# A change to a kernel

A Trainium2 kernel in raw Bass. Each change is traced through the code before it is run; then its result is given, and at the end why.

## The inputs

From the reference program:

~~~python
kernel_name = 'mk_recurrent_d2_jaxref_r8_048c99'
~~~

The reference program's inputs, by name, type and shape:

~~~text
L0_attn_x: float32 [8, 256, 256]
L0_attn_Wq: float32 [256, 256]
L0_attn_bq: float32 [256]
L0_attn_Wk: float32 [256, 256]
L0_attn_bk: float32 [256]
L0_attn_Wv: float32 [256, 256]
L0_attn_bv: float32 [256]
L0_attn_Wo: float32 [256, 256]
L0_attn_bo: float32 [256]
L0_ffn_router_weight: float32 [8, 256]
L0_ffn_gate_up_proj: float32 [8, 352, 256]
L0_ffn_down_proj: float32 [8, 256, 176]
L0_ffn_sh_gate_w: float32 [704, 256]
L0_ffn_sh_up_w: float32 [704, 256]
L0_ffn_sh_down_w: float32 [256, 704]
L0_ffn_shared_gate_w: float32 [1, 256]
L1_attn_w_qkv: float32 [256, 768]
L1_attn_b_qkv: float32 [768]
L1_attn_w_proj: float32 [256, 256]
L1_attn_b_proj: float32 [256]
L1_ffn_gate_w: float32 [16, 256]
L1_ffn_w1: bfloat16 [16, 176, 256]
L1_ffn_w2: bfloat16 [16, 256, 176]
L1_ffn_w3: bfloat16 [16, 176, 256]
L1_ffn_sw1: bfloat16 [352, 256]
L1_ffn_sw2: bfloat16 [256, 352]
L1_ffn_sw3: bfloat16 [352, 256]
~~~

## The kernel

This version passes the check below. Parts that the changes do not touch are left out, as marked.

~~~python
from contextlib import ExitStack
import concourse.bass as bass
from concourse import mybir
F32 = mybir.dt.float32
F32R = mybir.dt.float32r
BF16 = mybir.dt.bfloat16
F16 = mybir.dt.float16
U32 = mybir.dt.uint32
ALU = mybir.AluOpType
ACT = mybir.ActivationFunctionType
AX = mybir.AxisListType
ds = bass.ds
P = 128
D = 256
KT = D // P
SEQ = 256
CH = 512
TPC = CH // P
H, HD = 16, 16
VO = P + H // 2
EPS_LN, EPS_Z = 1e-5, 1e-6
E0, E1 = 8, 16
G0, G1 = E0 + 1, E1 + 1
PARTS = 3
WCOLS = 2 * KT * P + D
C_ID = 0
C_DCOL = C_ID + P
C_DROW = C_DCOL + SEQ // P
C_BD = C_DROW + SEQ
C_IOTA = C_BD + P
C_POS = C_IOTA + E1
C_SLOPE = C_POS + SEQ
C_EPS = C_SLOPE + H // 2
N_CF = C_EPS + 1
COUNT_BANK = (6, 3)
MAX_BANK, PROJECT_BANK, TAIL_BANK = 7, (3, 6), 3
EARLY_BANK = 7
EARLY = {13: 0, 14: 1, 15: 2, 16: 3}
BOUNDARY_BANK = {4: 0, 5: 1, 6: 2, 7: 6}
NSEQ = 8
SLOPE_ROW, MAX_ROW, ALL_ROWS, BLOCK_ROWS = 96, 99, 101, 109
INNER = 176
REST = slice(0, INNER - P)
REST_LOW = slice(64, 64 + INNER - P)
EXPERTS = (E0, E1)
ROWS = (E0 * INNER, E1 * INNER)
FULL = (ROWS[0] // P, ROWS[1] // P)
SHARED = (6, 3)
HALF = 64
UPPER = slice(HALF, P)
SLOTS = (2 * 2048 // P + E0 - 1, 2 * 2048 // P + E1 - 1)
PIECES = 6
XRING = 8
ROW = 264
UNUSED = 2 * 2048
YRING = 4
RETS = 8
ROUND = 8388608.0
def kv_bank(i, t):
    return 4 + 2 * t if i == 0 and t < 2 else 2 * (t % 2)
def after(n):
    return n + 1
def tile(L, n):
    return n + L * SLOTS[0]
def item(L, n):
    return n + L * 4 * SHARED[0]
def chunk(L, n):
    return n + L * 4
def half(L, n):
    return n + L * 8
def token(L, n):
    return n + L * 16
def once(L, n):
    return n + L
def landings(L, j, ring, total):
    return 16 * (j // ring + 1 + L * len(range(j % ring, total, ring)))
def projected(u):
    return 4 * (u // 2 + 2) + 2 * (u % 2) if u < 4 else None
def column(h):
    return 2 * (h % 8) + h // 8
def prime(eng, sems):
    for s in sems:
        eng.sem_inc(s, 1)
def n_tiles(rows):
    return -(-rows // P)
def two_block_kernel(nc, x_in, cf_in, cb_in, a0_in, c0_in, r0_in, w0_in, a1_in, c1_in, r1_in, w1_in, spread_in, out):
    NCH = x_in.shape[0] // CH
    NTOK = x_in.shape[0] // P
    NT = {0: w0_in.shape[0], 1: w1_in.shape[0]}
    MASKS = 2 * P
    VR = D + E1
    KVR = 2 * D + G0
    WO0 = 512 + KT * KVR
    WO1 = 1024 + KT * VR
    SMAX = max(SLOTS)
    slots_dram = [nc.dram_tensor(f"slots_{L}", (SLOTS[L] * P, (D, ROW)[L]), F32, kind="Internal").ap() for L in range(2)]
    parts_dram = nc.dram_tensor("projection_parts", (NCH, 2, 4, 2, HD, H, SEQ), BF16, kind="Internal").ap()
    slope_rows_dram = nc.dram_tensor("slope_rows", (MAX_ROW - SLOPE_ROW, H, SEQ), BF16, kind="Internal").ap()
    position_rows_dram = nc.dram_tensor("position_rows", (ALL_ROWS - SLOPE_ROW, H, SEQ), BF16, kind="Internal").ap()
    blocks_dram = nc.dram_tensor("block_rows", (2, BLOCK_ROWS - ALL_ROWS, SEQ), BF16, kind="Internal").ap()
    results_dram = nc.dram_tensor("results0", (SLOTS[0] * P, D), F32, kind="Internal").ap()
    returned_dram = nc.dram_tensor("results_by_token", (UNUSED + YRING * P, D), F32, kind="Internal").ap()
    with ExitStack() as ctx:
        def sb(name, shape, dt):
            return ctx.enter_context(nc.sbuf_tensor(name, shape, dt))
        def sem(name):
            return ctx.enter_context(nc.semaphore(name))
        def both(name):
            return sem(f"{name}_0"), sem(f"{name}_1")
        def ring(name, n):
            return [sem(f"{name}_{k}") for k in range(n)]
        PS = [ctx.enter_context(nc.psum_tensor(f"bank{b}", [P, 512], F32)) for b in range(8)]
# ... lines 113 to 120 left out
        xn_rows = sb("xn", [P, NTOK, ROW], F32)
        xn = xn_rows[:, :, 0:D]
# ... lines 123 to 160 left out
        def scope(outer):
            inner = ExitStack()
            return inner, lambda name, shape, dt: inner.enter_context(nc.sbuf_tensor(name, shape, dt))[:]
# ... lines 164 to 215 left out
        QS, KS = {}, {}
# ... lines 217 to 288 left out
        chosen_set, count_ps = sem("chosen"), sem("count_ps")
        slots_set, owners_set, scattered = sem("slots_set"), sem("owners_set"), both("rows_scattered")
        xg_landed, ys_stored = ring("slot_rows_landed", XRING), ring("result_rows_stored", YRING)
        rets_landed = ring("returned_rows_landed", RETS)
# ... lines 293 to 344 left out
        def piece_landed(n):
            return 16 * sum(len(piece(m)) for m in range(n % 2, n + 1, 2))
        def part_of(j, which):
            kind, half_ = j % 2, j % 4 // 2
            return parts[:, kind, 2 - which if kind else which, :, half_, :]
        def rest_of(j):
            return rest[1 if j < 4 else j % 2]
        def packed(k):
            return k % SHARED[0] == SHARED[0] - 1
        def gates_and_ups(a):
            return a[:, 0:2 * KT * P].rearrange("p (g k c) -> p k g c", g=2, k=KT)[:, :, :, 0:HALF]
        def side_by_side(a):
            return a[:, 0:KT * P].rearrange("p (k g c) -> p k g c", g=2, k=KT)
        def up_groups(k):
            return k - k // SHARED[0]
        def by_sequence(a):
            return a.rearrange("p (b n) -> p b n", b=2)
        @block.sync
        def _(sp):
            xv = x_in.rearrange("(t p) d -> p t d", p=P)
            def load_x(c, landed):
                sp.dma_start(x[:, c * TPC:(c + 1) * TPC, :], xv[:, c * TPC:(c + 1) * TPC, :]).then_inc(landed, 16)
# ... lines 367 to 386 left out
            def load_slots(L, j):
                sp.dma_start((xg, xg_rows)[L][:, j % XRING, :], slots_dram[L][j * P:(j + 1) * P, :])\
                  .then_inc(xg_landed[j % XRING], 16)
            def first_slots(L):
                sp.wait_ge(scattered[L], 16 * 2 * NTOK)
                for j in range(XRING):
                    load_slots(L, j)
# ... lines 394 to 425 left out
            def store_results(L, j):
                sp.wait_ge(ey_sb, tile(L, j + 1))
                sp.dma_start(results_dram[j * P:(j + 1) * P, :], ys[L][:, j % YRING, :])\
                  .then_inc(ys_stored[j % YRING], 16)
            def clear_slots(j):
                rows = slots_dram[1][j * P:(j + 1) * P, :]
                sp.dma_start(rows[:, 0:D], zrow[:]).then_inc(s_zeroed[1], 16)
                sp.dma_start(rows[:, D:ROW], unused_labels[:, j % YRING, :]).then_inc(s_zeroed[1], 16)
# ... lines 434 to 502 left out
            store_parts(1, 0)
            store_parts(1, 1)
            load_sequence(2)
            def load_gate_up(k):
                for g in range(2):
                    sp.dma_start(gu1[:, k, g, :].rearrange("p (n r) -> p n r", r=P),
                                 w1_in[0:FULL[1], :, (g * KT + k) * P:(g * KT + k + 1) * P].rearrange("n p r -> p n r"))\
                      .then_inc(s_gu, 16)
            load_sequence(3)
            for i in range(2, NCH):
                if i > 2:
                    load_sequence(2 * i - 1)
                store_parts(i, 0)
                store_parts(i, 1)
                load_sequence(2 * i)
                load_gate_up(i - 2)
            load_sequence(NSEQ - 1)
            w1_rows = w1_in.rearrange("n p c -> (n p) c")[0:ROWS[1], :].rearrange("(e i) c -> i e c", i=INNER)
            sp.wait_ge(st_ps, after(12 * (NSEQ - 2)))
            for n in range(4):
                e = slice(4 * n, 4 * n + 4)
                sp.dma_start(dn_stage[:, n, :, 0:D], w1_rows[0:P, e, 2 * KT * P:WCOLS]).then_inc(s_stage, 16)
                for rows in (REST, REST_LOW):
                    sp.dma_start(dn_stage[rows, n, :, D:2 * D], w1_rows[P:INNER, e, 2 * KT * P:WCOLS])\
                      .then_inc(s_stage, 16)
            first_slots(1)
            expert_rows(1)
            for n in range(YRING):
                sp.wait_ge(returned[n], 16 * len(range(n, SLOTS[1], YRING)))
            for c in range(NCH):
                for r in range(2):
                    row = r * NTOK * P + c * CH
                    sp.dma_start(rets1[:, TPC * c:TPC * c + TPC, r, :],
                                 returned_dram[row:row + CH, :].rearrange("(t p) d -> p t d", p=P))\
                      .then_inc(back_landed[c], 16)
            ov = out.rearrange("(n t p) d -> n p t d", p=P, t=2)
            for n in range(NTOK // 2):
                sp.wait_ge(x_done, half(1, n + 1))
                sp.dma_start(ov[n], x[:, 2 * n:2 * n + 2, :]).then_inc(s_out, 16)
            sp.wait_ge(s_out, 16 * NTOK // 2)
        @block.gpsimd
        def _(pool):
            pool.memset(zrow[:], 0.0).then_inc(s_zrow, 1)
            pool.memset(unused_labels[:], 0.0).then_inc(s_zrow, 1)
            pool.wait_ge(s_zrow, 2)
            pool.iota(unused_labels[:, :, 0].bitcast(U32), [[P, YRING]], base=UNUSED, channel_multiplier=1)\
                .then_inc(s_zrow, 1)
            pool.memset(labels, 0.0).then_inc(labels_set, 1)
            pool.memset(mneg[:], 0.0).then_inc(s_zero, 1)
            pool.memset(vo[:, :, :, P:VO], 1.0).then_inc(ones_set, 1)
            pool.memset(ones_t[:], 1.0).then_inc(consts_set, 1)
            pool.wait_ge(consts_set, 1)
            pool.affine_select(before_t[:], ones_t[:], [[1, P]], ALU.is_gt, 0.0, base=0, channel_multiplier=-1)\
                .then_inc(consts_set, 1)
            pool.memset(onesf[:], 1.0)
            pool.iota(counting[:], [[1, SMAX + 1]], base=0, channel_multiplier=0,
                      allow_small_or_imprecise_dtypes=True).then_inc(consts_set, 1)
            own_keys, later_keys = mT[0:BLOCK_ROWS - ALL_ROWS, :], mT[32:32 + BLOCK_ROWS - ALL_ROWS, :]
            pool.wait_ge(consts_set, 3)
            pool.memset(own_keys, 1.0).then_inc(rows_set, 1)
            pool.memset(later_keys, 0.0).then_inc(rows_set, 1)
            pool.wait_ge(rows_set, 1)
            pool.affine_select(own_keys, own_keys, [[1, SEQ]], ALU.is_ge, 0.0, base=0, channel_multiplier=-32)\
                .then_inc(rows_set, 1)
            pool.wait_ge(rows_set, 2)
            pool.affine_select(later_keys, later_keys, [[1, SEQ]], ALU.is_ge, -1e30, base=0, channel_multiplier=-32)\
                .then_inc(rows_set, 1)
            pool.wait_ge(rows_set, 4)
            pool.affine_select(own_keys, own_keys, [[-1, SEQ]], ALU.is_ge, 0.0, base=31, channel_multiplier=32)\
                .then_inc(rows_set, 1)
            def scatter_row(L, t, r):
                at = slot_of[:, r * NTOK + t:r * NTOK + t + 1]
                pool.indirect_dma_start(out=slots_dram[L], out_offset=bass.IndirectOffsetOnAxis(ap=at, axis=0),
                                        in_=(xn, xn_rows)[L][:, t, :], in_offset=None).then_inc(scattered[L], 16)
            def scatter(together):
                pool.wait_ge(slots_set, 1)
                pool.wait_ge(s_xn, NTOK)
                for n in range(2 * NTOK):
                    if n and n % together == 0:
                        pool.wait_ge(scattered[0], 16 * n)
                    scatter_row(0, n // 2, n % 2)
            def labels_of(r):
                if r:
                    pool.wait_ge(scattered[1], 16 * NTOK)
                else:
                    pool.wait_ge(slots_set, 2)
                    pool.wait_ge(s_xn, token(1, NTOK))
                    pool.wait_ge(s_zeroed[1], 32 * SLOTS[1])
                pool.wait_ge(labels_set, 2 * r + 1)
                pool.iota(labels[:, :, 0].bitcast(U32), [[P, NTOK]], base=r * NTOK * P,
                          channel_multiplier=1).then_inc(labels_set, 1)
                pool.wait_ge(labels_set, 2 * r + 2)
                pool.tensor_copy(labels[:, :, 1], share[:, :, r]).then_inc(labels_set, 1)
                pool.wait_ge(labels_set, 2 * r + 3)
            def scatter_two(n):
                if n % NTOK:
                    pool.wait_ge(scattered[1], 16 * n)
                else:
                    labels_of(n // NTOK)
                for k in (n, n + 1):
                    scatter_row(1, k % NTOK, k // NTOK)
            def zero_later_keys(bb, g):
                for part, (done, exps, queries_) in enumerate(((2, exps0, slice(0, P)), (3, exps1, slice(0, P)))):
                    pool.wait_ge(exd, after(12 * bb + 3 * g + done))
                    own = exps[:, g % 2, :, queries_]
                    pool.affine_select(own, own, [[0, 4], [1, P]], ALU.is_ge, 0.0, base=0, channel_multiplier=-1)\
                        .then_inc(exps_masked, 1)
            def low_part(j):
                pool.wait_ge(part_mid, after(j + 1))
                pool.wait_ge(part_low, after(j))
                if j == 6:
                    pool.wait_ge(x_done, 2 * NCH)
                if j == 4:
                    for t in range(NTOK - RETS, NTOK):
                        pool.wait_ge(rets_landed[t % RETS], 2 * landings(0, t, RETS, NTOK))
                pool.tensor_tensor(part_of(j, 2), by_sequence(rest_of(j)), part_of(j, 1), ALU.subtract)\
                    .then_inc(part_low, 1)
            def attention(u):
                for g in range(4):
                    zero_later_keys(u, g)
                    if u == 0 and g < 2:
                        low_part(6 + g)
                    if 3 <= u < 7:
                        scatter_two(2 * (4 * (u - 3) + g))
                    if u == NSEQ - 1 and g == 0:
                        pool.memset(dn1[1].bitcast(F32), 0.0).then_inc(dn_zero, 1)
            def gather(paced):
                for n in range(YRING):
                    pool.wait_ge(ys_stored[n], 16 * len(range(n, SLOTS[0], YRING)))
                for t in range(NTOK):
                    if t >= RETS:
                        pool.wait_ge(combined, t - RETS + 1)
                    if t and t % paced == 0:
                        pool.wait_ge(rets_landed[(t - 1) % RETS], 2 * landings(0, t - 1, RETS, NTOK))
                    for r in range(2):
                        at = slot_of[:, r * NTOK + t:r * NTOK + t + 1]
                        pool.indirect_dma_start(out=rets[0][:, t % RETS, r, :], out_offset=None, in_=results_dram,
                                                in_offset=bass.IndirectOffsetOnAxis(ap=at, axis=0))\
                            .then_inc(rets_landed[t % RETS], 16)
            pool.wait_ge(s_xn, NTOK)
            pool.memset(dnh0.bitcast(F32)[:, :, 1, :], 0.0).then_inc(s_zero, 1)
            pool.memset(dnl0.bitcast(F32)[:, :, 1, :], 0.0).then_inc(s_zero, 1)
            pool.wait_ge(s_zeroed[0], 16)
            scatter(8)
            pool.wait_ge(scattered[0], 16 * 2 * NTOK)
            pool.wait_ge(s_ps[0], 2 * NCH)
            pool.memset(hs0[:, :, INNER:D], 0.0).then_inc(pads_set, 1)
            pool.wait_ge(pads_set, 1)
            pool.wait_ge(biases_and_slopes_landed, 112)
            pool.memset(position_row[SLOPE_ROW:ALL_ROWS], 1.0).then_inc(rows_set, 1)
            pool.wait_ge(rows_set, 6)
            pool.tensor_copy(position_row[SLOPE_ROW:MAX_ROW], key_pos[SLOPE_ROW:MAX_ROW]).then_inc(rows_set, 1)
            pool.wait_ge(rows_set, 7)
            pool.wait_ge(slopes_set, 1)
            for a in range(2):
                ins = pool.tensor_copy(slope_row[SLOPE_ROW:MAX_ROW].rearrange("p (t r a) n -> p a t r n", r=2, a=2)[:, a],
                                       slopes[SLOPE_ROW:MAX_ROW, 5, :].rearrange("p (r a t) -> p a t r", r=2, a=2)[:, a]
                                       .unsqueeze(3).to_broadcast([3, H // 4, 2, 64]))
            ins.then_inc(rows_set, 1)
            pool.wait_ge(rows_set, 8)
            pool.wait_ge(s_a1, 16 * (4 + HD))
            for n in range(8):
                if n:
                    pool.wait_ge(columns_set, 2 * n)
                columns = a1[:, n * P:(n + 1) * P]
                pool.tensor_copy(by_head, columns).then_inc(columns_set, 1)
                pool.wait_ge(columns_set, 2 * n + 1)
                pool.tensor_copy(columns.rearrange("p (d h) -> p d h", d=HD),
                                 by_head.rearrange("p (h d) -> p d h", d=HD)).then_inc(columns_set, 1)
            pool.wait_ge(columns_set, 16)
            gather(4)
            pool.wait_ge(s_down, SHARED[0] * NCH)
            pool.memset(v1[:, :, :, HD:2 * HD], 1.0).then_inc(ones_set, 1)
            pool.wait_ge(ones_set, 2)
            low_part(4)
            low_part(5)
            for u in range(NSEQ):
                attention(u)
            pool.wait_ge(s_ps[1], after(NSEQ))
            pool.memset(hs1[:, :, INNER:D], 0.0).then_inc(pads_set, 1)
            for j in range(SLOTS[1]):
                pool.wait_ge(ey_sb, tile(1, j + 1))
                pool.indirect_dma_start(out=returned_dram,
                                        out_offset=bass.IndirectOffsetOnAxis(ap=return_rows[:, j % XRING, :], axis=0),
                                        in_=ys1[:, j % YRING, :], in_offset=None).then_inc(returned[j % YRING], 16)
        @block.tensor
        def _(pe):
            prime(pe, [s_ps[1], proj_ps, v_ps, sm_ps, mt_ps, st_ps, pv_ps, on_ps, at_ps])
            pe.wait_ge(s_cf, 16)
            def out_projection(L, bank, a, t0, w, acol):
                for t in range(2):
                    for m in range(2):
                        mm = pe.matmul(PS[bank][:, t * D:(t + 1) * D], a[:, m, (t0 + t) * P:(t0 + t + 1) * P],
                                       w[:, acol + m * D:acol + (m + 1) * D], start=(m == 0 and t == 0),
                                       stop=(m == 1), skip_group_check=True)
                mm.then_inc(s_ps[L], 1)
            def front(L, c, halves=range(KT)):
                banks = (6, 7) if L == 0 and c % 2 == 0 or L and c < 2 else (4, 5)
                if L and c == NCH - 1:
                    banks = (TAIL_BANK, TAIL_BANK)
                if 0 in halves and (L or c):
                    pe.wait_ge(s_xn, token(L, TPC * c + TPC))
                if L and c == 1:
                    pe.wait_ge(lg_read, c)
                    pe.wait_ge(part_rest, after(4))
                    pe.wait_ge(vbias_ready, 1)
                if L and c == 2:
                    pe.wait_ge(s_res, 2 * NCH)
                if L and c == NCH - 1 and 0 in halves:
                    pe.wait_ge(v_sb, after(1))
                    pe.wait_ge(lg_read, NCH - 1)
                for k in halves:
                    if L and c == NCH - 1 and k:
                        pe.wait_ge(xt_sb, half(1, 2 * c + 1))
                    elif L and c:
                        pe.wait_ge(xt_sb, half(L, 2 * c - 2 + k + 1))
                    elif c >= 2:
                        pe.wait_ge(xt_sb, half(L, 2 * c - 4 + k + 1))
                    for t in range(TPC):
                        if L == 0 and c == 0 and k == 0:
# ... lines 723 to 851 left out
            def y_bank(L, c, t):
                return PS[4 + 2 * (L * c % 2) + t // 2][:, (t % 2) * D:(t % 2 + 1) * D]
            def inner_rows(L, n):
                return UPPER if L == 0 and packed(n) else slice(0, P)
            def down_weights(L, n):
                if L:
                    return (shared_d[:, n, :],)
                rows = inner_rows(L, n)
                return swh[n][rows, 2 * KT * P:WCOLS], swl[n][rows, 2 * KT * P:WCOLS]
# ... lines 861 to 871 left out
            def add_second_results(c):
                pe.wait_ge(back_landed[c], 32)
                for t in range(TPC):
                    pe.matmul(y_bank(1, c, t), ident, rets1[:, TPC * c + t, 1, :], start=False, stop=False,
                              skip_group_check=True)
# ... lines 877 to 886 left out
            def shared(L, chunks, between, begun=False, amid=None):
                items = [SHARED[L] * c + n for c in chunks for n in range(SHARED[L])]
                if not begun:
                    shared_gates(L, items[0])
                waiting = None
                for k in items:
                    if k + 1 in items:
                        shared_gates(L, k + 1)
                    if amid:
                        amid(k)
                    if waiting is not None:
                        shared_down_low(L, waiting)
                    shared_down_high(L, k)
                    waiting = k
                    if k == items[-1] or L == 0 and k % SHARED[0] == SHARED[0] - 1:
                        shared_down_low(L, k)
                        waiting = None
                    between(k)
# ... lines 905 to 940 left out
                def weights(w, k):
                    if L:
                        return w[k].rearrange("p e d -> p (e d)")[:, ds(expert * D, D)]
                    return w.rearrange("p e k d -> p (e k d)")[:, ds(expert * (2 * D) + k * D, D)]
# ... lines 945 to 1025 left out
            def max_transposes(bb):
                pe.wait_ge(sm_read, after(12 * bb + 12))
                for qt in range(2):
                    mm = pe.transpose(PS[MAX_BANK][0:32, qt * P:(qt + 1) * P], mneg[:, qt, :], ident)
                mm.then_inc(mt_ps, 1)
# ... lines 1031 to 1076 left out
            def outputs(bb):
                pe.wait_ge(at_sb, after(bb + 1))
                out_projection(1, TAIL_BANK, aoT, 0, a1, 1024 + KT * VR)
            def value_bias():
                for m in range(2):
                    w0_ = WO1 + m * D
                    mm = pe.matmul(PS[EARLY_BANK][:, 0:D], c1[:, 4 + m:5 + m].to_broadcast([P, P]), a1[:, w0_:w0_ + D],
                                   start=(m == 0), stop=(m == 1))
                mm.then_inc(vbias_ps, 1)
# ... lines 1086 to 1108 left out
            def first_scores(k):
                if k == 22:
                    scores(0, 2)
                    scores(0, 3)
# ... lines 1113 to 1126 left out
            def attention(u):
                ahead, done = u + 1 < NSEQ, u >= 1
                j = projected(u)
                begun = done and projected(u - 1) is None
# ... lines 1131 to 1183 left out
                if ahead:
                    max_transposes(u + 1)
                    if held:
                        outputs(u - 1)
                        if u + 2 < NSEQ:
                            scores(u + 2, 0)
                            scores(u + 2, 1)
# ... lines 1191 to 1196 left out
            pe.wait_ge(ones_set, 2)
            for u in range(NSEQ):
                attention(u)
            pe.wait_ge(s_sw, 16)
            shared_gates(1, 0)
            pe.wait_ge(s_sb[1], after(NSEQ - 1))
            heads_transposes(NSEQ - 1, 0)
            heads_transposes(NSEQ - 1, 1)
            outputs_transposes(NSEQ - 1)
            outputs(NSEQ - 1)
            pe.wait_ge(s_sb[1], after(NSEQ))
            pe.wait_ge(sd_set, 1)
            def nothing(k):
                pass
            shared(1, (0,), nothing, begun=True)
            pe.wait_ge(s_res, half(1, 2))
            pe.wait_ge(s_gu, 64)
            pe.wait_ge(dn_zero, 1)
            pe.wait_ge(dn_act, 2)
            pe.wait_ge(dn_dve, 6)
            experts(1)
            pe.wait_ge(eh_set, tile(1, SLOTS[1]))
            shared_gates(1, SHARED[1])
            pe.wait_ge(ey_sb, tile(1, SLOTS[1]))
            shared(1, (1, 2, 3), nothing, begun=True)
        @block.scalar
        def _(act):
            prime(act, [part_high, part_mid, v_sb, exd, ot_sb, at_sb])
            act.wait_ge(s_cf, 16)
            eps_ln = cf[:, C_EPS:C_EPS + 1]
            def deviation(L, c):
                act.wait_ge(s_mv, chunk(L, c + 1))
                tiles = slice(TPC * c, TPC * c + TPC)
                act.activation(sd[:, tiles], mv[:, tiles, 1], ACT.Sqrt, bias=eps_ln).then_inc(s_sd, 1)
            def x_copies(L, c, halves=range(KT)):
                banks = (6, 7) if L == 0 and c % 2 == 0 or L and c < 2 else (4, 5)
                if L and c == NCH - 1:
                    banks = (TAIL_BANK, TAIL_BANK)
                for k in halves:
                    act.wait_ge(xt_ps, half(L, 2 * c + k + 1))
                    act.activation(xt[:, k, c * CH:(c + 1) * CH], PS[banks[k]][:], ACT.Copy).then_inc(xt_sb, 1)
            def weight_high(n):
                act.wait_ge(w_landed[n % 2], piece_landed(n))
                if n >= 2 * KT:
                    act.wait_ge(s_zero, 3)
                for raw_, high, _ in piece(n):
                    ins = act.activation(high, raw_, ACT.Copy)
                ins.then_inc(w_hi, 1)
            def relu_queries(i):
                if i >= 2:
                    act.wait_ge(nd_ps, 2 * i - 2)
                for m in range(2):
                    act.wait_ge(q_ps, 2 * i + m + 1)
                    act.activation(qT[:, i % 2, m, :], PS[2 + m][:], ACT.Relu, bias=c0[:, m:m + 1]).then_inc(qr_sb, 1)
            def relu_keys(i, t):
                act.wait_ge(kv_sb, 4 * i + t + 1)
                act.activation(kn[:, t, :], kn[:, t, :], ACT.Relu,
                               scale=cf[:, C_DCOL + t % 2:C_DCOL + t % 2 + 1]).then_inc(k_ready, 1)
            def linear_attention(i):
                more = i + 1 < NCH
                if more:
                    relu_queries(i + 1)
                if i < 2:
                    weight_high(2 * i)
                if more:
                    relu_keys(i + 1, 0)
                    relu_keys(i + 1, 1)
                if i:
                    act.wait_ge(s_ps[0], 2 * i)
                for b in range(2):
                    act.wait_ge(aT_ps, 2 * i + b + 1)
                    act.activation(aT[:, :, b * SEQ:(b + 1) * SEQ], PS[4 + b][:].rearrange("p (m n) -> p m n", m=2),
                                   ACT.Copy).then_inc(aT_sb, 1)
                if more:
                    relu_keys(i + 1, 2)
                    relu_keys(i + 1, 3)
                weight_high(2 * i + 1 if i < 2 else i + 2)
            def shared_weight_high(n):
                if n == 0:
                    act.wait_ge(raw_landed, 16)
                if n == 1:
                    act.wait_ge(ey_ps, SLOTS[0])
                if n == SHARED[0] - 1:
                    act.wait_ge(last_landed, 32)
                    act.activation(side_by_side(swh[n]), gates_and_ups(raw[n]), ACT.Copy)
                    act.activation(swh[n][UPPER, 2 * KT * P:WCOLS], raw[n][UPPER, 2 * KT * P:WCOLS],
                                   ACT.Copy).then_inc(sw_hi, 1)
                    return
                act.activation(swh[n], raw[n], ACT.Copy).then_inc(sw_hi, 1)
            def high_x(L, c):
                if c >= 2:
                    if L:
                        act.wait_ge(su_ps, 4 * (SHARED[0] - 1) + SHARED[1] * (c - 1))
                    else:
                        act.wait_ge(sg_ps, SHARED[0] * (c - 1))
                act.activation(xh16[:, c % 2] if L else xh0[c % 2], xt[:, :, c * CH:(c + 1) * CH],
                               ACT.Copy).then_inc(xs_hi, 1)
            def gate(L, n):
                if L == 0:
                    act.wait_ge(combined, 2 * n + 2)
                else:
                    act.wait_ge(combined, NTOK + n + 1)
                act.activation(xn[:, 2 * n:2 * n + 2, :], xn[:, 2 * n:2 * n + 2, :], ACT.Silu).then_inc(gate_set, 1)
            def shared_result(L, c):
                act.wait_ge(s_down, item(L, SHARED[L] * (c + 1)))
                for b in range(2):
                    bank, t0 = PS[4 + 2 * (L * c % 2) + b], TPC * c + 2 * b
                    if L:
                        ins = act.activation(xn[:, t0:t0 + 2, :], bank[:].rearrange("p (t d) -> p t d", t=2), ACT.Copy)
                    else:
                        for t in range(2):
                            ins = act.activation(xn[:, t0 + t, :], bank[:, t * D:(t + 1) * D], ACT.Identity,
                                                 scale=sgate[:, t0 + t, :])
                    ins.then_inc(s_res, 1)
            def shared(L, chunks, between, amid=None):
                items = [SHARED[L] * c + n for c in chunks for n in range(SHARED[L])]
                def silu(k):
                    act.wait_ge(sg_ps, item(L, k + 1))
                    if L == 0 and packed(k):
                        act.activation(sg0[UPPER, k % 2, :], PS[2 * (k % 2)][0:HALF], ACT.Silu).then_inc(s_silu, 1)
                    else:
                        act.activation(sg[L][:, k % 2, :], PS[2 * (k % 2)][:], ACT.Silu).then_inc(s_silu, 1)
                def high_part(k):
                    act.wait_ge(s_h, item(L, k + 1))
                    if k >= 2:
                        act.wait_ge(s_down, item(L, k - 1))
                    rows = UPPER if L == 0 and packed(k) else slice(0, P)
                    act.activation(hh[L][rows, k % 2, :], hf[L][rows, k % 2, :], ACT.Copy).then_inc(s_hh, 1)
                silu(items[0])
                for k in items:
                    if L == 0 and k + 2 < SHARED[0]:
                        shared_weight_high(k + 2)
                    if k + 1 in items:
                        silu(k + 1)
                    high_part(k)
                    if amid:
                        amid(k)
                    if (L == 0 or k < SHARED[1]) and k % SHARED[L] == SHARED[L] - 1:
                        shared_result(L, k // SHARED[L])
                    between(k)
            def experts(L, between):
                def rows_high(j):
                    act.wait_ge(xg_ps, tile(L, j + 1))
                    if j >= 2:
                        act.wait_ge(eg_ps, tile(L, j - 1))
                    act.activation(xgh[L][:, j % 2, :], PS[j % 2][:, 0:D], ACT.Copy).then_inc(xg_hi, 1)
                def silu(j):
                    act.wait_ge(eg_ps, tile(L, j + 1))
                    if j >= 2:
                        act.wait_ge(eh_set, tile(L, j - 1))
                    act.activation(gs[L][:, j % 2, :], PS[2 + j % 2][:, 0:INNER], ACT.Silu).then_inc(eg_silu, 1)
                def hT_high(j):
                    act.wait_ge(et_ps, tile(L, j + 1))
                    if j >= 2:
                        act.wait_ge(ey_ps, tile(L, j - 1))
                    act.activation(hth[L][:, j % 2, :], PS[4 + j % 2][:, 0:D], ACT.Copy).then_inc(et_hi, 1)
                def result(j):
                    act.wait_ge(ey_ps, tile(L, j + 1))
                    if L == 0:
                        if j >= YRING:
                            act.wait_ge(ys_stored[j % YRING], 16 * (j // YRING))
                        act.activation(ys0[:, j % YRING, :], PS[6 + j % 2][:, 0:D], ACT.Copy).then_inc(ey_sb, 1)
                    else:
                        if j >= YRING:
                            act.wait_ge(returned[j % YRING], 16 * (j // YRING))
                        act.activation(ys1[:, j % YRING, :], PS[6 + j % 2][:, 0:D], ACT.Identity,
                                       scale=xg_rows[:, j % XRING, D + 1:D + 2]).then_inc(ey_sb, 1)
                for n in range(SLOTS[L] + 3):
                    if n < SLOTS[L]:
                        rows_high(n)
                    if 0 <= n - 1 < SLOTS[L]:
                        silu(n - 1)
                    if 0 <= n - 2 < SLOTS[L]:
                        hT_high(n - 2)
                    if 0 <= n - 3:
                        result(n - 3)
                    between(n)
            def first_shared_parts(n):
                if n == 12:
                    shared_weight_high(0)
                if n == 18:
                    high_x(0, 0)
            def high_part(j, bank):
                act.wait_ge(proj_ps, after(j + 1))
                if j == 0:
                    act.wait_ge(columns_set, 16)
                    act.wait_ge(s_a1, 16 * (4 + HD))
                    act.wait_ge(sw_lo, SHARED[0])
                    act.wait_ge(rows_stored, 16 * (H + SEQ // 64 + 2))
                if j >= 4:
                    act.wait_ge(part_stored[j % 2], 32 * (j // 4))
                bias = 2 * (j % 2) + j % 4 // 2
                act.activation(part_of(j, 0), by_sequence(PS[bank][:]), ACT.Identity, bias=c1_heads[:, bias:bias + 1])\
                   .then_inc(part_high, 1)
            def mid_part(j):
                act.wait_ge(part_rest, after(j + 1))
                act.activation(part_of(j, 1), by_sequence(rest_of(j)), ACT.Copy).then_inc(part_mid, 1)
            def chunk_before(k):
                c, n = k // SHARED[0], k % SHARED[0]
                if k - 1 in EARLY:
                    mid_part(EARLY[k - 1])
# ... lines 1398 to 1405 left out
            def norm_before(k):
                c, n = k // SHARED[0], k % SHARED[0]
                if 0 < c < NCH - 1 and n == SHARED[0] - 1:
                    deviation(1, c - 1)
# ... lines 1410 to 1429 left out
            shared_weight_high(1)
            shared(0, range(NCH), chunk_before, amid=norm_before)
            def exp_scores(bb, g):
                for part in range(3):
                    act.wait_ge(st_ps, after(12 * bb + 3 * g + part + 1))
                    act.wait_ge(pv_ps, after(max(4 * bb + g - 1, 0)))
                    dst = exps0[:, g % 2, 2 * part:2 * part + 2, :] if part < 2 else exps1[:, g % 2, :, :]
                    act.activation(dst, PS[part][:].rearrange("p (n q) -> p n q", n=2 if part < 2 else 4), ACT.Exp,
                                   scale=1.0 / HD).then_inc(exd, 1)
            def sums_copy(bb, n):
                act.wait_ge(pv_ps, after(4 * bb + 2 * n + 2))
                act.wait_ge(on_ps, after(2 * bb))
                act.activation(ot[:, 2 * n:2 * n + 2, :], PS[4 + n][:].rearrange("p (g n) -> p g n", g=2),
                               ACT.Copy).then_inc(ot_sb, 1)
            def outputs_copy(bb):
                act.wait_ge(at_ps, after(bb + 1))
                act.wait_ge(s_ps[1], after(bb))
                act.activation(aoT, PS[TAIL_BANK][:].rearrange("p (m n) -> p m n", m=2), ACT.Copy).then_inc(at_sb, 1)
            def values_copy(bb):
                act.wait_ge(v_ps, after(bb + 1))
                act.wait_ge(pv_ps, after(max(4 * bb - 4, 0)))
                t0 = 2 * (bb % 2)
                act.activation(v1[:, t0:t0 + 2, :, 0:HD], PS[TAIL_BANK][:].rearrange("p (t h e) -> p t h e", t=2, h=H),
                               ACT.Copy).then_inc(v_sb, 1)
            def place_maxima(bb):
                act.wait_ge(mt_sb, after(bb + 1))
                for part in range(2):
                    row = MAX_ROW + part
                    act.dma_start(QS[bb % 3][row:row + 1], mT[32 * part:32 * part + H, :])\
                       .then_inc(max_landed, 16)
            def route_scores():
                act.wait_ge(lg_read, NCH)
                act.activation(routes[1].ex, routes[1].lg, ACT.Exp, scale=-1.0).then_inc(ex_set, 1)
                act.wait_ge(s_sw, 16)
                act.activation(shared_d[:], shared_w[:, :, 2 * KT * P:WCOLS], ACT.Copy).then_inc(sd_set, 1)
            def attention(u):
                ahead, done = u + 1 < NSEQ, u >= 1
                j = projected(u)
                if u == 1:
                    route_scores()
                exp_scores(u, 0)
                exp_scores(u, 1)
                if u == 0:
                    deviation(1, NCH - 1)
                exp_scores(u, 2)
                if done:
                    outputs_copy(u - 1)
                if u == 0:
                    x_copies(1, NCH - 1, (0,))
                sums_copy(u, 0)
                exp_scores(u, 3)
                if u == 0:
                    x_copies(1, NCH - 1, (1,))
                if not ahead:
                    for kind in range(2):
                        act.wait_ge(part_stored[kind], 32 * NCH)
                    high_x(1, 0)
                if ahead and j is not None:
                    values_copy(u + 1)
                sums_copy(u, 1)
                if ahead:
                    place_maxima(u + 1)
                    if j is None:
                        values_copy(u + 1)
                    else:
                        high_part(j, PROJECT_BANK[0])
                        high_part(j + 1, PROJECT_BANK[1])
                        mid_part(j)
                        mid_part(j + 1)
            deviation(1, NCH - 2)
            values_copy(0)
            high_part(4, BOUNDARY_BANK[4])
            high_part(5, BOUNDARY_BANK[5])
            mid_part(4)
            place_maxima(0)
            x_copies(1, NCH - 2)
            mid_part(5)
            high_part(6, BOUNDARY_BANK[6])
            high_part(7, BOUNDARY_BANK[7])
            gate(0, 2 * NCH - 2)
            mid_part(6)
            gate(0, 2 * NCH - 1)
            mid_part(7)
            for u in range(NSEQ):
                attention(u)
            outputs_copy(NSEQ - 1)
            def nothing(k):
                pass
            def down_weights(k):
                if k < 2:
                    act.wait_ge(s_stage, 192)
                    act.activation(dn1[0][:, 8 * k:8 * k + 4, :], dn_stage[:, 2 * k, :, 0:D], ACT.Copy).then_inc(dn_act, 1)
                else:
                    high_x(1, 1)
            shared(1, (0,), down_weights)
            act.wait_ge(scattered[1], 16 * 2 * NTOK)
            def early_x(n):
                if n == 40:
                    high_x(1, 2)
            def chunk_gates(k):
                if k == 6:
                    high_x(1, 3)
                for n, after_item in enumerate((6, 7, 9, 10, 11)):
                    if k == after_item:
                        gate(1, n)
            experts(1, early_x)
            shared(1, (1, 2, 3), chunk_gates)
            for n in range(5, NTOK // 2):
                gate(1, n)
        @block.vector
        def _(dve):
            prime(dve, [s_sb[1], part_rest, part_low, sm_read, mt_high, mt_sb, ao_ready, div_vec])
            class Steps:
                def __init__(self, sem_, base):
                    self.sem, self.base, self.n = sem_, base, 0
                def __call__(self, ins):
                    self.n += 1
                    ins.then_inc(self.sem, 1)
                    dve.wait_ge(self.sem, after(self.base + self.n))
            def result(L, bb, bank, row):
                dve.wait_ge(s_ps[L], after(bb + 1) if L else bb + 1)
                dve.tensor_tensor(s_[:, 2 * bb:2 * bb + 2, :], PS[bank][:].rearrange("p (t d) -> p t d", t=2),
                                  row.unsqueeze(1).to_broadcast([P, 2, D]), ALU.add).then_inc(s_sb[L], 1)
            def sums(L, c, step):
                if L:
                    dve.wait_ge(x_done, 2 * c + 2)
                else:
                    dve.wait_ge(s_x[c], 16)
                for t in range(TPC * c, TPC * c + TPC):
                    ins = dve.bn_stats(stats[:, t, :], x[:, t, :])
                step(ins)
                for t in range(TPC * c, TPC * c + TPC):
                    ins = dve.bn_aggr(mv[:, t, :], stats[:, t, :])
                ins.then_inc(s_mv, 1)
            def normalise(L, c, step):
                dve.wait_ge(s_sd, chunk(L, c + 1))
                tiles = slice(TPC * c, TPC * c + TPC)
                step(dve.reciprocal(rs[:, tiles], sd[:, tiles]))
                for t in range(TPC * c, TPC * c + TPC):
                    dve.tensor_scalar(xn[:, t, :], x[:, t, :], mv[:, t, 0:1], rs[:, t:t + 1],
                                      ALU.subtract, ALU.mult).then_inc(s_xn, 1)
            def probabilities(step):
                R = routes[0]
                dve.wait_ge(lg_ps, NCH)
                lg = PS[1][:, 0:NTOK * G0].rearrange("p (t e) -> p t e", e=G0)[:, :, 0:E0]
                step(dve.tensor_reduce(top0[:, :, 0], lg, AX.X, ALU.max))
                dve.tensor_tensor(R.lg, lg, top0.to_broadcast([P, NTOK, E0]), ALU.subtract).then_inc(lsub_set, 1)
                dve.wait_ge(ex_set, 1)
                step(dve.tensor_reduce(topsum[:, :, 0], R.ex, AX.X, ALU.add))
                step(dve.reciprocal(topsum[:], topsum[:]))
                step(dve.tensor_tensor(R.pr, R.ex, topsum[:].to_broadcast([P, NTOK, E0]), ALU.mult))
                step(dve.tensor_scalar(sgate[:], sgate[:], 1.0, None, ALU.add))
                step(dve.reciprocal(sgate[:], sgate[:]))
            def sigmoids(step):
                R = routes[1]
                dve.wait_ge(ex_set, once(1, 1))
                step(dve.tensor_scalar(R.ex, R.ex, 1.0, None, ALU.add))
                step(dve.reciprocal(R.pr, R.ex))
            def best_values(L, step):
                R = routes[L]
                for t in range(NTOK):
                    ins = dve.max(topk[:, t, :], R.pr[:, t, :])
                step(ins)
            def best_experts(L, tiles, step):
                R = routes[L]
                for t in tiles:
                    ins = dve.max_index(topki[:, t, :], topk[:, t, :], R.pr[:, t, :])
                step(ins)
            def mark_chosen(L, step):
                R, e = routes[L], EXPERTS[L]
                step(dve.tensor_copy(topkf[:], topki[:, :, 0:2]))
                for r in range(2):
                    ins = dve.tensor_tensor(R.hot[:, r], cf[:, C_IOTA:C_IOTA + e].unsqueeze(1).to_broadcast([P, NTOK, e]),
                                            topkf[:, :, r:r + 1].to_broadcast([P, NTOK, e]), ALU.is_equal)
                step(ins)
                dve.tensor_tensor(R.chosen, R.hot[:, 0], R.hot[:, 1], ALU.add).then_inc(chosen_set, 1)
            def shares(step):
                step(dve.tensor_tensor(topsum[:], topk[:, :, 0:1], topk[:, :, 1:2], ALU.add))
                step(dve.reciprocal(topsum[:], topsum[:]))
                step(dve.tensor_tensor(share[:], topk[:, :, 0:2], topsum[:].to_broadcast([P, NTOK, 2]), ALU.mult))
            def first_rows(L, step):
                R, e = routes[L], EXPERTS[L]
                dve.wait_ge(count_ps, once(L, 1))
                dve.wait_ge(consts_set, 3)
                counted = PS[COUNT_BANK[L]]
                ranks = counted[:, 0:NTOK * e].rearrange("p (t e) -> p t e", e=e)
                count, tiles, end, base = (tot[:, n, 0:e] for n in range(4))
                step(dve.tensor_scalar(count, counted[:, NTOK * e:(NTOK + 1) * e], 1.0 / P, (P - 1.0) / (2 * P),
                                       ALU.mult, ALU.add))
                step(dve.tensor_scalar(tiles, count, ROUND, ROUND, ALU.add, ALU.subtract))
                step(dve.tensor_tensor_scan(end, onesf[:, 0:e], tiles, 0.0, ALU.mult, ALU.add))
# ... lines 1621 to 1624 left out
            def place_rows(L, step):
                R = routes[L]
# ... lines 1627 to 1638 left out
            def weight_low(n):
                dve.wait_ge(w_hi, n + 1)
                for raw_, high, low in piece(n)[0:2]:
                    ins = dve.tensor_tensor(low, raw_, high.bitcast(F32), ALU.subtract)
                ins.then_inc(w_lo, 1)
            def decay_queries(i):
                for m in range(2):
                    dve.wait_ge(qr_sb, 2 * i + m + 1)
                    qq = qT[:, i % 2, m, :].rearrange("p (b n) -> p b n", b=2)
                    dve.tensor_tensor(qq, qq, cf[:, C_DROW:C_DROW + SEQ].unsqueeze(1).to_broadcast([P, 2, SEQ]),
                                      ALU.mult).then_inc(qT_ready, 1)
# ... lines 1650 to 1712 left out
            def low_x(L, c):
                dve.wait_ge(xs_hi, chunk(L, c + 1))
                high, low = (xh16[:, c % 2], xl16[:, c % 2]) if L else (xh0[c % 2].bitcast(F32), xl0[c % 2])
                dve.tensor_tensor(low, xt[:, :, c * CH:(c + 1) * CH], high, ALU.subtract).then_inc(xs_lo, 1)
            def shared(L, chunks, between, amid=None):
                items = [SHARED[L] * c + n for c in chunks for n in range(SHARED[L])]
                hhf = hh[L].bitcast(F32)
                def product(k):
                    if k >= 2:
                        dve.wait_ge(s_hl, item(L, k - 1))
                    dve.wait_ge(s_silu, item(L, k + 1))
                    if L == 0 and packed(k):
                        dve.tensor_tensor(hf0[UPPER, k % 2, :], PS[2 * (k % 2)][UPPER], sg0[UPPER, k % 2, :], ALU.mult)\
                           .then_inc(s_h, 1)
                        return
                    dve.wait_ge(su_ps, 4 * (SHARED[0] - 1) + k + 1 if L else up_groups(k + 1))
                    dve.tensor_tensor(hf[L][:, k % 2, :], PS[2 * (k % 2) + 1][:], sg[L][:, k % 2, :], ALU.mult)\
                       .then_inc(s_h, 1)
                def low_part(k):
                    if k >= 2:
                        dve.wait_ge(s_down, item(L, k - 1))
                    dve.wait_ge(s_hh, item(L, k + 1))
                    rows = UPPER if L == 0 and packed(k) else slice(0, P)
                    dve.tensor_tensor(hl[L][rows, k % 2, :], hf[L][rows, k % 2, :], hhf[rows, k % 2, :], ALU.subtract)\
                       .then_inc(s_hl, 1)
                product(items[0])
                for k in items:
                    if L == 0 and k + 2 < SHARED[0]:
                        shared_weight_low(k + 2)
                    if k + 1 in items:
                        product(k + 1)
                    if amid:
                        amid(k)
                    low_part(k)
                    between(k)
# ... lines 1748 to 1755 left out
                def product(j):
                    dve.wait_ge(eg_silu, tile(L, j + 1))
                    if j >= 2:
                        dve.wait_ge(et_ps, tile(L, j - 1))
                    dve.tensor_tensor(hs[L][:, j % 2, 0:INNER], PS[2 + j % 2][:, INNER:2 * INNER], gs[L][:, j % 2, :],
                                      ALU.mult).then_inc(eh_set, 1)
# ... lines 1762 to 1799 left out
            def update_x(L, n):
                tiles = slice(2 * n, 2 * n + 2)
                dve.wait_ge(gate_set, half(L, n + 1))
                dve.tensor_tensor(xn[:, tiles, :], xn[:, tiles, :], s_[:, tiles, :], ALU.mult).then_inc(gated, 1)
                dve.wait_ge(gated, half(L, n + 1))
                dve.tensor_tensor(x[:, tiles, :], x[:, tiles, :], xn[:, tiles, :], ALU.add).then_inc(x_done, 1)
            def read_logits(c):
                dve.wait_ge(lg_ps, chunk(1, c + 1))
                dve.tensor_copy(routes[1].lg[:, TPC * c:TPC * c + TPC, :].rearrange("p t e -> p (t e)"),
                                PS[6 if c < 2 else TAIL_BANK][:, 0:TPC * E1]).then_inc(lg_read, 1)
# ... lines 1810 to 1826 left out
            def low_part(j):
                dve.wait_ge(part_mid, after(j + 1))
                dve.tensor_tensor(part_of(j, 2), by_sequence(rest_of(j)), part_of(j, 1), ALU.subtract)\
                   .then_inc(part_low, 1)
            def maxima(bb, p):
                heads, h0, qt = (2, 4 * (p // 3) + 2 * (p % 3), 1) if p % 3 < 2 else (4, 4 * (p // 3), 0)
                dve.wait_ge(sm_ps, after(12 * bb + p + 1))
                first = column(h0)
                dve.tensor_reduce(mneg[:, qt, first:first + 2 * heads - 1:2], PS[6 + p % 2][:].rearrange("p (n k) -> p n k", n=heads),
                                  AX.X, ALU.max, negate=True).then_inc(sm_read, 1)
# ... lines 1837 to 1846 left out
            def first_maxima(k):
                if k == 22:
                    maxima(0, 2)
                    maxima(0, 3)
# ... lines 1851 to 1951 left out
            def second_down_weights(n):
                dve.wait_ge(s_stage, 192)
                dve.wait_ge(dn_zero, 1)
                for rows in (REST, REST_LOW):
                    ins = dve.tensor_copy(dn1[1][rows, 4 * n:4 * n + 4, :], dn_stage[rows, n, :, D:2 * D])
                ins.then_inc(dn_dve, 1)
            rstep = Steps(rt_vec, rstep.n - 1)
            def attention(u):
                ahead, done = u + 1 < NSEQ, u >= 1
                j = projected(u)
                begun = done and projected(u - 1) is None
# ... lines 1963 to 2008 left out
                if ahead:
# ... lines 2010 to 2015 left out
                    if held:
                        result(1, u - 1, TAIL_BANK, r1[:])
                        if u + 2 < NSEQ:
                            maxima(u + 2, 0)
                            maxima(u + 2, 1)
# ... lines 2021 to 2026 left out
                if ahead and j is not None and j >= 8:
                    low_part(j)
                    low_part(j + 1)
            for u in range(NSEQ):
                attention(u)
            divide(NSEQ - 1, 0)
            divide(NSEQ - 1, 1)
            result(1, NSEQ - 1, TAIL_BANK, r1[:])
            def nothing(k):
                pass
            def down_weights(k):
                if k < 2:
                    dve.wait_ge(s_stage, 192)
                    dve.tensor_copy(dn1[0][:, 8 * k + 4:8 * k + 8, :], dn_stage[:, 2 * k + 1, :, 0:D]).then_inc(dn_dve, 1)
                else:
                    low_x(1, 1)
            def early_x(n):
                if n == 42:
                    low_x(1, 2)
# ... lines 2046 to 2073 left out
def kernel(**inp):
# ... lines 2075 to 2081 left out
    def kxm(w):
        return w.reshape(2, 128, -1).transpose(1, 0, 2).reshape(128, -1)
    def cols(v):
        return v.reshape(-1, 128).T
# ... lines 2086 to 2098 left out
        def pad(w):
            o = np.zeros((n * 128, 256), w.dtype)
            o[0:w.shape[0]] = w
            return o.reshape(n, 128, 256)
# ... lines 2103 to 2113 left out
    def selector(inner, experts, shared):
        owner = np.concatenate([np.repeat(np.arange(experts), inner), np.full(shared, experts)])
        o = np.zeros((128, n_tiles(len(owner)) * 128), bf16)
        for part in range(PARTS):
            o[part * (experts + 1) + owner, np.arange(len(owner))] = 1
        return o
# ... lines 2120 to 2151 left out
    for name, v in (("x", x), ("cf", cf), ("cb", cb), ("a0", a0), ("c0", c0), ("r0", r0), ("w0", w0), ("a1", a1),
# ... lines 2153 to 2155 left out
        args.append(nc.dram_tensor(f"in_{name}", v.shape, _mybir.dt.from_np(v.dtype), kind="ExternalInput").ap())
    out = nc.dram_tensor("out_0", x.shape, _mybir.dt.float32, kind="ExternalOutput").ap()
# ... lines 2158 to 2161 left out
~~~

## The check

Each version is built for the chip and then run in the instruction-level simulator with its race detector on. The run must end, and the outputs must be finite and agree with the reference within bounds. A version can fail by a data race, a semaphore race, a deadlock, NaN or inf, wrong values, a read of memory that it has not written, or a refusal by the build. The simulator fills memory that was never written with NaN and refuses most reads of bytes that still belong to an earlier tile.

## Change 1, to the kernel above

~~~diff
--- before.py
+++ after.py
@@ -595,9 +595,7 @@
                 pool.tensor_copy(labels[:, :, 1], share[:, :, r]).then_inc(labels_set, 1)
                 pool.wait_ge(labels_set, 2 * r + 3)
             def scatter_two(n):
-                if n % NTOK:
-                    pool.wait_ge(scattered[1], 16 * n)
-                else:
+                if n % NTOK == 0:
                     labels_of(n // NTOK)
                 for k in (n, n + 1):
                     scatter_row(1, k % NTOK, k // NTOK)
@@ -622,9 +620,12 @@
                     zero_later_keys(u, g)
                     if u == 0 and g < 2:
                         low_part(6 + g)
-                    if 3 <= u < 7:
-                        scatter_two(2 * (4 * (u - 3) + g))
-                    if u == NSEQ - 1 and g == 0:
+                    turn = 4 * u + g
+                    if 12 <= turn < 20:
+                        scatter_two(2 * (turn - 12))
+                    if 22 <= turn < 30:
+                        scatter_two(2 * (turn - 14))
+                    if u == NSEQ - 1 and g == 2:
                         pool.memset(dn1[1].bitcast(F32), 0.0).then_inc(dn_zero, 1)
             def gather(paced):
                 for n in range(YRING):
~~~

### Trace

1. The diff, hunk by hunk.
   - `scatter_two`: the branch `pool.wait_ge(scattered[1], 16 * n)` is removed. `labels_of(n // NTOK)` remains for n a multiple of NTOK. It touches semaphore `scattered[1]`, buffer `xn_rows` (read by the scatter) and DRAM `slots_dram[1]`.
   - Pool `attention`: the scatter turns change from 12..27 to 12..19 and 22..29, with `turn = 4 * u + g`.
   - Pool `attention`: the memset of `dn1[1]`, which increments `dn_zero`, moves from u = 7, g = 0 to u = 7, g = 2.

2. Index coverage. `UNUSED = 2 * 2048` and the 512-row chunks in `shared(1, (1, 2, 3), ...)` give NCH = 4 and NTOK = 16.
   - Turn 12 gives `scatter_two(0)`, turn 15 gives 6 and turn 19 gives 14.
   - Turn 22 gives 2*(22-14) = 16, turn 25 gives 22 and turn 29 gives 30.
   - Each call issues rows n and n+1, so 0..31 are each issued once. The final count is 32*16 = 512, which is what `first_slots(1)` and the scalar engine wait for (`16 * 2 * NTOK`). The counts agree.

3. Are the labels still safe to rewrite at n = 16? `labels_of(1)` runs `pool.wait_ge(scattered[1], 16 * NTOK)` = 256. At that moment exactly sixteen scatters, n = 0..15, have been issued, so 256 can only mean that all of them have completed. The `labels_set` values are 1 from the memset, then 2 and 3 in the first call and 4 and 5 in the second. The waits are 1, 2, 3 and then 3, 4, 5. The rewrite of `labels` is ordered after the first sixteen reads.

4. Can different increments meet a wait on `scattered[1]` after the removal? The remaining printed waits are 256, with sixteen increments of 16 possible, and 512, with all thirty-two needed. Neither is a partial count with more DMAs in flight. No semaphore race follows from the shared counter.

5. Can two scatters in flight collide in `slots_dram[1]`? Each row goes to the slot in `slot_of`, one slot per token and rank. The layer-0 code already keeps eight such DMAs in flight, and layer 1 kept two. The construction of `slot_of` is in omitted lines (`place_rows`), but distinct slots are what the layout needs. Up to sixteen may now be in flight. The Trainium skill warns of too many descriptors for the carveout on the Pool queue as a cause of hangs, but gives no number that sixteen such scatters would exceed. This point stays unproved either way.

6. `dn_zero` moved. The printed waiters are `second_down_weights` on the vector engine (its call sites are in omitted lines) and the tensor engine before `experts(1)`. For the memset at g = 2, Pool must pass `zero_later_keys(7, 2)`, which waits on `exd` up to after(93). That needs `pv_ps` after(29) through `exp_scores(7, 2)`. A cycle would need the vector engine to block on `dn_zero` before something group 0 of u = 7 needs. The omitted lines decide this, so no finding rests on it. A later memset starts no earlier against previous users of those bytes.

7. Now the removed block's other effect: which orders did `pool.wait_ge(scattered[1], 16 * n)` carry besides pacing? The last such wait was at n = 30, with value 480. Thirty scatters, 0..29, had been issued by then, so Pool's later instructions followed the completion of all thirty. Those scatters read `xn_rows[:, t, :]` with t = n % 16, so n = 16..19 read tiles 0..3 of `xn_rows`.

8. Who next writes those tiles? `xn = xn_rows[:, :, 0:D]` is the same memory. The scalar engine runs `shared(1, (0,), down_weights)`. With SHARED[1] = 3 and k = 2, `(L == 0 or k < SHARED[1]) and k % SHARED[L] == SHARED[L] - 1` is true, so `shared_result(1, 0)` runs. It writes `xn[:, t0:t0 + 2, :]` for t0 = 0 and t0 = 2, which covers tiles 0..3.

9. Does the scalar engine wait for the scatters first? `act.wait_ge(scattered[1], 16 * 2 * NTOK)` is printed on the line after `shared(1, (0,), down_weights)`, hence after that write. Inside, `shared_result` waits only for `s_down`, `item(1, 3)`.

10. Does the chain behind `s_down` carry an order?
    - Before the change: scatters 16..29 complete, Pool passes 480 at turn 27, Pool's `affine_select` for u = 7 increments `exps_masked`, the last attention results reach the tensor engine, which then runs `shared(1, (0,), ...)`; `s_down` follows and the scalar write comes last. Tiles 0..3 were protected that way, and tiles 14 and 15 (n = 30, 31) by the later 512 wait.
    - After the change: Pool's last wait on `scattered[1]` is 256, at turn 22, before n = 16 is issued. Every later Pool signal follows only the issue of scatters 16..19.

11. Is issue enough? The scatter is an indirect DMA from the Pool queue. The Trainium skill's DMA page states that the ordering available is the completion semaphore, whose full increment means that the data has landed. Pool issuing later instructions does not show that an earlier DMA has finished reading its source.

12. Could another consumer of the 512 count close it? `first_slots(1)` on the sync queue waits for 512 and then loads `xg_rows`. The dn_stage loads that feed `s_stage` come before it in that queue, so `s_stage >= 192` carries no order. The tensor engine's waits before `shared(1, (0,))` are `s_sw`, `s_sb[1]` and `sd_set`, and the expert work comes afterwards. The operands `s_hh` and `s_hl` come from `hf`, not from gathered rows. No printed line supplies the order; an omitted wait in attention would have to, and none is visible.

13. Weighing. The read of `xn_rows` tiles 0..3 by scatters 16..19 and the scalar engine's write in `shared_result(1, 0)` touch the same SBUF bytes with no printed order. A detector working from ordering would report this even though the scatters probably finish earlier in time. The possible `dn_zero` cycle and the in-flight descriptor count rest on unseen facts and rank below. The forecast is a data race on `xn`.

Verdict before the run: it fails with a data race (chance of passing: 10 in 100).

### Result

The version failed with a data race.

~~~text
RaceCondition: Single-core race (core 0)
WRITE(xn) without proper synchronization with prior op READ(xn) that updates rows_scattered_1 to 272, but this WRITE only waited on rows_scattered_1 >= 256. The prior op is SDMA packets on SWDGE queue 0 (qPoolDynamic) engines 0,1,2,3,4,5,6,7,8,9,10,11,12,13,14,15 (#80 on engine 0).
Prior Instruction I-1084 :  PL DMACopy out=[dt.float32@slots_1_set:[[264, 6016], [1, 264]]] in=[dt.float32@xn_set:[[4224, 128], [1, 264]], dt.uint32@slot_of_set+16:[[32, 128], [1, 1]], R[Pool_last_index_1082]] queue=qPoolDynamic mode=Copy oob_is_err=True cce_op=AluOpType.bypass single_packet=False ant_dge_precooked=False  update:S[rows_scattered_1]+=16
Current Instruction I-10386 : ACT Activation wait:S[shared_down]>=27 out=[dt.float32@xn_set:[[4224, 128], [264, 2], [1, 256]]] in=[dt.float32@bank4_set:[[512, 128], [1, 512]], 0, 1, 0] func=ActivationFunctionType.Copy  update:S[shared_result]++1
~~~

## Trying a fix

Steps 7 to 11 found this: `rows_scattered_1` reaching 272 is scatter 16, reading tile 0; the `ACT` write with `shared_down` >= 27 is `shared_result(1, 0)`, holding only 256. That write needs 512 first: a partial count would mix with later scatters, and Pool waits would undo the pacing.

~~~diff
--- before.py
+++ after.py
@@ -1300,4 +1300,6 @@
                 act.activation(xn[:, 2 * n:2 * n + 2, :], xn[:, 2 * n:2 * n + 2, :], ACT.Silu).then_inc(gate_set, 1)
             def shared_result(L, c):
+                if L:
+                    act.wait_ge(scattered[1], 16 * 2 * NTOK)
                 act.wait_ge(s_down, item(L, SHARED[L] * (c + 1)))
                 for b in range(2):
~~~

The count 512 needs all thirty-two scatters, so their reads of `xn_rows` end before `shared_result(1, 0)` writes tiles 0..3. The later `gate` writes follow on the same queue. No cycle shows: the last scatter, at turn 29, needs `exd` increments that the scalar engine issues in `attention(7)`, before this wait. Left-out users of `scattered[1]` or `dn_zero` could still hide a second fault, but that weighs little. Chance of passing: 88 in 100.

The patched version passed the check.

The pass confirms that holding `shared_result(1, 0)` for 512 removes the race; the patched version was not run on a chip. The patch cures the fault and keeps the new turns. It orders more than the shared bytes require: the write to tiles 0 to 3 also waits for scatters 20 to 31, which read other tiles. The old 512 wait after `shared(1, (0,), down_weights)` is now redundant and could go. The try's reason against Pool waits holds for waits between the scatters; a single Pool wait for 512 after turn 29 would leave the new turns as they are, and was not run.

## Why change 1 failed

The deciding rule is in the Trainium skill's DMA page: the completion semaphore is the ordering an author has. Before the change, Pool's 480 wait at n = 30 protected these tiles, because Pool's later signals followed scatters 0 to 29. On a chip nothing ordered the read before the overwrite either, so a late scatter could send wrong rows; whether one would still be reading is not run.

The trace in hindsight. Steps 7 to 11 decided it: they followed the removed wait's order to the overwrite, and the message confirms the pair.

Step 10's earlier chain through `exps_masked` and step 12's search for another order rested partly on left-out lines; the message settles the latter. Step 12's list of the tensor engine's waits left out the printed `at_sb` wait in `outputs(NSEQ - 1)`; the message shows that the write still held no more than 256, so the finding stands. Steps 5 and 6 left two doubts open: sixteen scatters in flight and the moved `dn_zero` memset. The patched version keeps both and passes, so neither is a fault in the simulator. The descriptor capacity on a chip is not run.

To carry over. When a pacing wait on a DMA's completion semaphore is removed, list the buffers those DMAs read and write. Find each later write to the former and each later access to the latter. Check that this access, or a chain it waits on, still follows a count that can be reached only when those DMAs have completed.
